# A change to a kernel

A Trainium2 kernel in raw Bass for eight cores. Each change is traced through the code before it is run; then its result is given, and at the end why.

## The reference

~~~python
import numpy as np
import jax
import jax.numpy as jnp
def _softmax(x, axis=-1):
    return jax.nn.softmax(x, axis=axis)
def _gelu(x):
    return jax.nn.gelu(x, approximate=True)
def _silu(x):
    return jax.nn.silu(x)
def _sigmoid(x):
    return jax.nn.sigmoid(x)
def _layernorm(x, axis=-1, eps=1e-5):
    m = jnp.mean(x, axis=axis, keepdims=True)
    v = jnp.var(x, axis=axis, keepdims=True)
    return (x - m) / jnp.sqrt(v + eps)
def _scatter_add(tgt, idx, src, axis=0):
    return tgt.at[idx].add(src)
def _segment_sum(src, seg, n):
    return jax.ops.segment_sum(src, seg, n)
kernel_name = 'mk_prb_d1_jaxref_1024_1d85bb'
def setup_inputs(seed: int = 0):
    np.random.seed(seed)
    _w = jnp.asarray
    def _L0_attn_setup():
        import jax, jax.numpy as jnp
        import numpy as np
        B, T, DM, H, D = (2, 4096, 1024, 16, 64)
        HD = H * D
        PHASE_SCALE = 10.0
        def _multiscale_phasors(num_heads, head_dim):
            d = np.arange(head_dim, dtype=np.float32) / head_dim
            base = 10000.0 ** (-d)
            head_scale = 2.0 ** (-np.arange(num_heads, dtype=np.float32))
            return jnp.asarray(2.0 * np.pi * head_scale[:, None] * base[None, :], dtype=jnp.float32)
        def _holo_fused_step(v, binder, probe):
            mem = jnp.cumsum(v * binder, axis=1)
            t = v.shape[1]
            scale = jnp.sqrt(jnp.arange(1, t + 1, dtype=jnp.float32))[None, :, None, None]
            return jnp.real(mem * probe) / scale
        key = jax.random.key(seed)
        k0, k1, k2, k3 = jax.random.split(key, 4)
        x = jax.random.normal(k0, (B, T, DM), jnp.float32)
        Wk = jax.random.normal(k1, (DM, HD), jnp.float32) / np.float32(np.sqrt(DM))
        Wv = jax.random.normal(k2, (DM, HD), jnp.float32) / np.float32(np.sqrt(DM))
        Wo = jax.random.normal(k3, (HD, DM), jnp.float32) / np.float32(np.sqrt(HD))
        gate = jnp.full((H, 2), 0.5, jnp.float32)
        freqs = _multiscale_phasors(H, D)
        return {'x': x, 'Wk': Wk, 'Wv': Wv, 'Wo': Wo, 'gate': gate, 'freqs': freqs}
    _L0_attn_in = _L0_attn_setup()
    def _L0_ffn_setup():
        import jax, jax.numpy as jnp
        import numpy as np
        NUM_EXPERTS = 8
        N_EMBD = 1024
        D_FF = 4 * N_EMBD
        B, S = (4, 2048)
        key = jax.random.key(seed)
        ks = jax.random.split(key, 6)
        x = jax.random.normal(ks[0], (B, S, N_EMBD), dtype=jnp.float32)
        gate_w = jax.random.normal(ks[1], (N_EMBD, NUM_EXPERTS), dtype=jnp.float32) * 0.02
        w1 = jax.random.normal(ks[2], (NUM_EXPERTS, N_EMBD, D_FF), dtype=jnp.float32) * 0.02
        b1 = jnp.zeros((NUM_EXPERTS, D_FF), dtype=jnp.float32)
        w2 = jax.random.normal(ks[3], (NUM_EXPERTS, D_FF, N_EMBD), dtype=jnp.float32) * 0.02
        b2 = jnp.zeros((NUM_EXPERTS, N_EMBD), dtype=jnp.float32)
        return {'x': x, 'gate_w': gate_w, 'w1': w1, 'b1': b1, 'w2': w2, 'b2': b2}
    _L0_ffn_in = _L0_ffn_setup()
    _d = {
        "L0_attn_x": _L0_attn_in["x"],
        "L0_attn_Wk": _L0_attn_in["Wk"],
        "L0_attn_Wv": _L0_attn_in["Wv"],
        "L0_attn_Wo": _L0_attn_in["Wo"],
        "L0_attn_gate": _L0_attn_in["gate"],
        "L0_attn_freqs": _L0_attn_in["freqs"],
        "L0_ffn_gate_w": _L0_ffn_in["gate_w"],
        "L0_ffn_w1": _L0_ffn_in["w1"],
        "L0_ffn_b1": _L0_ffn_in["b1"],
        "L0_ffn_w2": _L0_ffn_in["w2"],
        "L0_ffn_b2": _L0_ffn_in["b2"],
    }
    _x0 = _d["L0_attn_x"]
    _d["L0_attn_x"] = jax.random.normal(jax.random.fold_in(jax.random.key(seed), 1), (4, 4096, 1024), dtype=_x0.dtype)
    del _x0
    return _d
def reference(L0_attn_x, L0_attn_Wk, L0_attn_Wv, L0_attn_Wo, L0_attn_gate, L0_attn_freqs, L0_ffn_gate_w, L0_ffn_w1, L0_ffn_b1, L0_ffn_w2, L0_ffn_b2):
    def _L0_attn_ref(x, Wk, Wv, Wo, gate, freqs):
        import jax, jax.numpy as jnp
        import numpy as np
        B, T, DM, H, D = (2, 4096, 1024, 16, 64)
        HD = H * D
        PHASE_SCALE = 10.0
        def _multiscale_phasors(num_heads, head_dim):
            d = np.arange(head_dim, dtype=np.float32) / head_dim
            base = 10000.0 ** (-d)
            head_scale = 2.0 ** (-np.arange(num_heads, dtype=np.float32))
            return jnp.asarray(2.0 * np.pi * head_scale[:, None] * base[None, :], dtype=jnp.float32)
        def _holo_fused_step(v, binder, probe):
            mem = jnp.cumsum(v * binder, axis=1)
            t = v.shape[1]
            scale = jnp.sqrt(jnp.arange(1, t + 1, dtype=jnp.float32))[None, :, None, None]
            return jnp.real(mem * probe) / scale
        Bb, Tt, _ = x.shape
        k_real = (x @ Wk).reshape(Bb, Tt, H, D)
        v = (x @ Wv).reshape(Bb, Tt, H, D).astype(jnp.complex64)
        k = jnp.exp(1j * (k_real * PHASE_SCALE))
        t = jnp.arange(Tt, dtype=jnp.float32)
        rotors = jnp.exp(1j * (t[:, None, None] * freqs))[None]
        out_pos = _holo_fused_step(v, rotors, jnp.conj(rotors))
        k_shifted = jnp.roll(k, 1, axis=1).at[:, 0].set(0.0)
        out_assoc = _holo_fused_step(v, jnp.conj(k_shifted), k)
        g_pos = gate[:, 0][None, None, :, None]
        g_assoc = gate[:, 1][None, None, :, None]
        out = out_pos * g_pos + out_assoc * g_assoc
        return out.reshape(Bb, Tt, HD) @ Wo
    def _L0_ffn_ref(x, gate_w, w1, b1, w2, b2):
        import jax, jax.numpy as jnp
        import numpy as np
        NUM_EXPERTS = 8
        N_EMBD = 1024
        D_FF = 4 * N_EMBD
        B, S = (4, 2048)
        Bb, Ss, D = x.shape
        x_flat = x.reshape(-1, D)
        router_logits = x_flat @ gate_w
        router_probs = jax.nn.softmax(router_logits, axis=-1)
        expert_idx = jnp.argmax(router_probs, axis=-1)
        expert_w = jnp.take_along_axis(router_probs, expert_idx[:, None], axis=1)[:, 0]
        out = jnp.zeros_like(x_flat)
        for e in range(NUM_EXPERTS):
            h = jax.nn.gelu(x_flat @ w1[e] + b1[e], approximate=False)
            y = h @ w2[e] + b2[e]
            sel = expert_idx == e
            out = out + jnp.where(sel, expert_w, 0.0)[:, None] * y
        return out.reshape(Bb, Ss, D)
    x = L0_attn_x
    xn = _layernorm(x, axis=-1)
    x = x + _L0_attn_ref(xn, L0_attn_Wk, L0_attn_Wv, L0_attn_Wo, L0_attn_gate, L0_attn_freqs) + _L0_ffn_ref(xn, L0_ffn_gate_w, L0_ffn_w1, L0_ffn_b1, L0_ffn_w2, L0_ffn_b2)
    return x
~~~

## The kernel

This version passes the check below. Parts that the changes do not touch are left out, as marked.

~~~python
import contextlib
import numpy as np
import ml_dtypes
import concourse.bass as bass
import concourse.mybir as mybir
from concourse.bass_utils import run_bass_kernel_spmd
F32 = mybir.dt.float32
BF16 = mybir.dt.bfloat16
I32 = mybir.dt.int32
AF = mybir.ActivationFunctionType
ALU = mybir.AluOpType
AX = mybir.AxisListType
P = 128
KT = 8
DM = KT * P
NCT = 32
DFF = NCT * P
NE = 8
NLT = 16
TOWN = NLT * P
RT = 96
CAP = 3 * RT
XROWS = NE * CAP
LAST = (NE - 1) * CAP
CH = 512
LR = 256
NRING = 6
NCS = 3
NRES = 13
NYG = 4
MAGIC = 12582912.0
INV_2PI = 0.15915493667125702
C1 = 6.28125
C2 = 0.0019353071795864769
PI_LO = 3.1415925025939941
# ... lines 36 to 38 left out
class Line:
    def __init__(self, sem):
        self.sem, self.n, self.q = sem, 0, []
    def op(self, fn, *toks):
        self.n += 1
        self.q.append((toks, fn, self.sem, 1))
        return (self.sem, self.n)
    def quiet(self, fn, *toks):
        self.q.append((toks, fn, None, 0))
    def dma(self, slot, fn, *toks):
        slot.n += 16
        self.q.append((toks, fn, slot.sem, 16))
        return (slot.sem, slot.n)
    def run(self, eng):
        seen = {}
        for toks, fn, sem, step in self.q:
            for tok in toks:
                if tok is not None and seen.get(id(tok[0]), 0) < tok[1]:
                    seen[id(tok[0])] = tok[1]
                    eng.wait_ge(tok[0], tok[1])
# ... lines 59 to 64 left out
    def tok(self):
        return (self.sem, self.n)
def build_program():
    nc = bass.Bass("TRN2", target_bir_lowering=False)
    ein = lambda nm, shp, dt=F32: nc.dram_tensor(nm, shp, dt, kind="ExternalInput")
    xown = ein("xown", [TOWN, DM])
# ... lines 71 to 82 left out
    y_d = nc.dram_tensor("ys", [1 + LAST, DM], BF16)
    ym_d = nc.dram_tensor("ym", [1 + XROWS, DM], BF16)
# ... lines 85 to 87 left out
    def sb(nm, cols, dt=F32, off=None):
        size = cols * (4 if dt in (F32, I32) else 2)
        if off is None:
            off = at[0]
            at[0] += (size + 31) // 32 * 32
        return nc.alloc_sbuf_tensor_at(nm, [P, cols], dt, offset=off), off
    wks, final_off = sb("wks", KT * DM, BF16)
    wvs, _ = sb("wvs", KT * DM, BF16)
    rot, _ = sb("rot", KT * 2 * LR)
# ... lines 97 to 104 left out
    resf = [sb("resf%d" % i, DM, F32, final_off + 2 * KT * DM + 4096 * i)[0]
# ... lines 106 to 112 left out
    xsT, xsT_off = sb("xsT", KT * CAP, BF16)
    yT, yT_off = sb("yT", KT * CAP, BF16)
    iot = sb("iot", CAP, F32, yT_off)[0]
# ... lines 116 to 119 left out
    pth = sb("pth", KT * LR, F32, pp_off)[0]
    pn = sb("pn", KT * LR, F32, cs_off)[0]
    lgT = sb("lgT", CH, F32, cs_off + 4 * KT * LR)[0]
    r1 = at[0]
    z = [sb("z%d" % k, KT * CH, BF16)[0] for k in range(4)]
    yg = [sb("yg%d" % k, DM, BF16)[0] for k in range(NYG)]
    fxn = yg[2:]
    poh = [sb("poh%d" % i, CAP, BF16, r1 + 24576 + 2 * CAP * i)[0] for i in range(NLT)]
    assert 2 * CAP * NLT <= 8192 + 4096
# ... lines 129 to 131 left out
    cf, _ = sb("cfs", 640)
    cb, _ = sb("cbs", 384, BF16)
    gws = cf[:, 576:640]
    tau, tau_off = sb("tau_s", LR)
    one, _ = sb("one", 8)
    st, _ = sb("st", 2 * 12)
    mv, _ = sb("mv", 2 * 4)
    al, _ = sb("al", KT * 8)
    cpos, _ = sb("cpos", KT * 2)
    cas, _ = sb("cas", KT * 2)
# ... lines 142 to 150 stand in the diff
    wtok, _ = sb("wtok", NLT)
    wall, _ = sb("wall", NLT)
    pall, _ = sb("pall", NLT)
    ball, _ = sb("ball", NLT)
    base, _ = sb("base", 1)
    flag, _ = sb("flag", 2, I32)
    gidx, _ = sb("gidx", NLT, I32)
    idx, _ = sb("idx", 3 * NE, I32)
# ... lines 159 to 162 left out
    idh, _ = sb("idh", 3 * NE)
    zrow, _ = sb("zrow", 64, BF16)
    assert at[0] <= nc.sbuf_usable_end, at[0]
    ident = cf[:, 0:128]
    FC, GP, GA, RS, BM, PC, TR, TI, DESC, EC = 128, 136, 144, 152, 168, 169, 170, 176, 192, 200
    B1, B2 = 208, 464
    identb = cb[:, 0:128]
    trib = cb[:, 128:256]
    onesb = cb[:, 256:384]
    ps = lambda nm: es.enter_context(nc.psum_tensor(nm, [P, CH], F32))
    yb = [ps("yb%d" % k) for k in range(4)]
    wb = [ps("wb%d" % k) for k in range(4)]
    bank_free = [()] * 4
    bank_at = [0]
    def bank():
        k = bank_at[0] % 4
        bank_at[0] += 1
        return k, wb[k], bank_free[k]
    sem = lambda nm: es.enter_context(nc.semaphore(nm))
    T, V, S = Line(sem("t")), Line(sem("v")), Line(sem("s"))
    Y, G = Line(sem("y")), Line(sem("g"))
# ... lines 184 to 188 left out
    d_io, d_wkv, d_wo, d_xs, d_ys = [slot(n) for n in ("io", "wkv", "wo", "xs", "ys")]
    d_ring = [slot("ring%d" % k) for k in range(NRING)]
    d_rf = [slot("rf%d" % k) for k in range(NRES)]
    d_out = [slot("out%d" % k) for k in range(NRES)]
    d_yg = [slot("yg%d" % k) for k in range(NYG)]
    d_z, d_wt, d_w7, d_og, d_fin = [slot(n) for n in ("z", "wt", "w7", "og", "fin")]
    def ap(t, off, dims):
        return bass.AP(t, off, dims)
    t_set = Y.dma(d_set, lambda e: e.dma_start(cf[:], cf_d[:, :]))
    t_set = Y.dma(d_set, lambda e: e.dma_start(cb[:], cb_d[:, :]))
    t_set = Y.dma(d_set, lambda e: e.dma_start(
        tau[:], ap(tau_d, 0, [[0, P], [1, LR]])))
    for k, val in enumerate((MAGIC, PI_HALF, 0.0, 1e-5)):
        V.op(lambda e, k=k, val=val: e.memset(one[:, k:k + 1], val))
# ... lines 203 to 209 stand in the diff
        Y.dma(d_z, lambda e, t_=t_: e.dma_start(
            ap(t_, 0, [[64, 16], [1, 64]]), zrow[0:16, :]), t_ini)
    def load_iota(*toks):
        return Y.dma(d_io, lambda e: e.dma_start(
# ... lines 214 to 230 stand in the diff
    t = V.op(lambda e: e.tensor_scalar(col(1), col(0), INV_2PI, MAGIC, ALU.mult, ALU.add), t)
    t = V.op(lambda e: e.tensor_scalar(col(1), col(1), MAGIC, None, ALU.subtract), t)
    t = V.op(lambda e: e.scalar_tensor_tensor(col(2), col(1), -C1, col(0), ALU.mult, ALU.add), t)
    t = V.op(lambda e: e.scalar_tensor_tensor(col(2), col(1), -C2, col(2), ALU.mult, ALU.add), t)
    t_a = V.op(lambda e: e.tensor_scalar(col(2), col(2), PI_LO, -PI_LO, ALU.min, ALU.max), t)
    t_al2 = [None]
    def rotor_sines():
        t1 = S.op(lambda e: e.activation(rv3(0), rv3(1), AF.Abs), t_r[0])
        t2 = S.op(lambda e: e.activation(col(3), col(2), AF.Abs), t_a)
        S.op(lambda e: e.activation(rv3(0), rv3(0), AF.Sin, bias=c_half, scale=-1.0), t1, t_ini)
        S.op(lambda e: e.activation(rv3(1), rv3(1), AF.Sin))
        S.op(lambda e: e.activation(col(4), col(3), AF.Sin, bias=c_half, scale=-1.0), t2)
        t_al = S.op(lambda e: e.activation(col(5), col(2), AF.Sin))
        t_al2[0] = V.op(lambda e: e.tensor_scalar(col(6), col(5), -1.0, None, ALU.mult), t_al)
        carry_t[0] = t_al2[0]
# ... lines 246 to 249 left out
    w3 = lambda t_: ap(t_, 0, [[KT * DM, P], [DM, KT], [1, DM]])
    wsrc = lambda t_: ap(t_, 0, [[DM, P], [DM * P, KT], [1, DM]])
    pieces = []
    for e_ in range(NE):
        for q in range(8):
            pieces.append((ap(w1, e_ * DM * DFF + (q % 2) * 4 * P * DFF + (q // 2) * DM,
                              [[DFF, P], [DFF * P, 4], [1, DM]]), 4, DM))
        for h in range(2):
            for q in range(4):
                pieces.append((ap(w2, e_ * DFF * DM + q * KT * P * DM + h * CH,
# ... lines 260 to 275 left out
    fx_free = [None] * 2
# ... lines 277 to 306 left out
    def rows_own(i, t_nf):
        k3 = i % 3
        t_b = S.op(lambda e: e.activation(xnb[k3][:], xnf[i % 2][:], AF.Identity),
                   t_nf, xr_free[k3])
        xr_free[k3] = Y.dma(d_xr[k3], lambda e: e.dma_start(
            xr_d[i * P:(i + 1) * P, :], xnb[k3][:]), t_b)
        return t_b
    def turn_own(i, t_nf):
        s2 = i % 2
        got = []
        for h in range(2):
            kb, b, free = bank()
            for a in range(4):
# ... lines 320 to 322 left out
                if a < 3:
                    T.quiet(f, t_nf, t_set, *free)
                else:
                    t_tr = T.op(f)
            got.append((kb, b, t_tr))
        return got
    def put_own(i, got):
        ev = []
        for h, (kb, b, t_tr) in enumerate(got):
            dst = ap(xn32, 4 * h * CH + (i % 4) * P, [[KT * CH, P], [CH, 4], [1, P]])
            t_f = S.op(lambda e, d=dst, b=b: e.activation(
                d, ap(b, 0, [[CH, P], [P, 4], [1, P]]), AF.Identity), t_tr, xn32_free[0])
# ... lines 335 to 344 stand in the diff
                b[0:NE, c], gws[:, kt * NE:(kt + 1) * NE],
# ... lines 346 to 359 stand in the diff
            b, c = lgp(i)
            lg_t[i] = T.op(lambda e, b=b, c=c, i=i: e.transpose(
                b[:, c:c + NE], lgT[0:NE, (i % 4) * P:(i % 4 + 1) * P], cf[0:NE, 0:NE]), t_c)
        if i0 < 12:
            lgT_free[0] = lg_t[i]
    def row8(t_, off, n):
        return ap(t_, off, [[64, P], [1, n], [0, NE]])
    def slots(cols, first, t, below=XROWS):
        n = cols.stop - cols.start
        q = lambda k: rd4[:, k * n:(k + 1) * n]
        V.op(lambda e: e.tensor_scalar(q(0), pall[:, cols], first, None, ALU.subtract), t)
        t = V.op(lambda e: e.tensor_scalar(q(1), pall[:, cols], first, 0.0,
                                           ALU.subtract, ALU.is_ge))
        t = V.op(lambda e: e.scalar_tensor_tensor(
            q(1), q(0), float(CAP), q(1), ALU.is_lt, ALU.mult), t)
        V.op(lambda e: e.tensor_tensor(q(2), q(0), ball[:, cols], ALU.add))
        t = V.op(lambda e: e.tensor_tensor(wtok[:, cols], wall[:, cols], q(1), ALU.mult), t)
# ... lines 377 to 398 stand in the diff
        l3 = ap(idh, NE - 1, [[3 * NE, RT], [NE, 3]])
        t = V.op(lambda e: e.scalar_tensor_tensor(
            idz[0:RT, :], l3, 0.0, cf[0:RT, TR:TR + 3], ALU.is_equal, ALU.mult), t_idx[0])
        return V.op(lambda e: e.scalar_tensor_tensor(
# ... lines 403 to 470 stand in the diff
    def fh_norm(*fs):
        for f in fs:
            k, t_x = loaded.pop(0)
            fh_k[f] = (k, stats(k, t_x))
        for f in fs:
            fh_k[f] = (fh_k[f][0], rstd(*fh_k[f]))
        for f in fs:
            k, t = fh_k[f]
            nf_t[f] = norm(k, fxn[f % 2], t, fx_free[f % 2])
            pull()
    fh_k, nf_t = {}, {}
    def turn_rows(f):
        s2, ci, tt = f % 2, f // 4, f % 4
        kb, b, free = bank()
        bb = b[:].bitcast(BF16)
        for kt in range(KT):
            fn = lambda e, kt=kt: e.transpose(
                bb[:, kt * P:(kt + 1) * P], fxn[s2][:, kt * P:(kt + 1) * P], identb)
            if kt < KT - 1:
                T.quiet(fn, nf_t[f], t_set, *free)
            else:
                t_tr = T.op(fn)
        fx_free[s2] = t_tr
        dst = ap(chunk_buf(ci), tt * P, [[KT * CH, P], [CH, KT], [1, P]])
        t_e = S.op(lambda e: e.activation(
            dst, bb.rearrange("p (k t) -> p k t", k=KT), AF.Identity),
            t_tr, *buf_free[ci % 2 if ci < 4 else 0])
        bank_free[kb] = (t_e,)
        x_ready[ci] = (t_e,)
# ... lines 500 to 509 left out
    sin_t, cos_t, rneg_t, v_t, body_t = {}, {}, {}, {}, {}
    z_t = {}
    t_wkv = [None]
    def kv(s):
        ci, j, sl = s // 8, s % 8, s % NCS
        src = chunk_buf(ci)
        toks = []
        banks = []
        for w_ in (wks, wvs):
            kb, b, free = bank()
# ... lines 520 to 531 left out
        free = body_t.get(s - NCS)
# ... lines 533 to 535 left out
        bank_free[k0] = (t_u,)
        v_t[s] = S.op(lambda e: e.activation(vb[sl][:], b1[:], AF.Identity), toks[1])
        bank_free[k1] = (v_t[s],)
# ... lines 539 to 552 left out
        t2 = V.op(lambda e: e.tensor_scalar(m2[:, 3:4], re, nsa(j), None, ALU.mult))
# ... lines 554 to 565 left out
    def sums(s):
# ... lines 567 to 585 left out
        t_e = assoc(1)
        t_e = V.op(lambda e: e.tensor_tensor(
            cas[:, 2 * j:2 * j + 2], cas[:, 2 * j:2 * j + 2], m4[:], ALU.add), t_e)
        carry_t[0] = t_e
        body_t[s] = t_e
# ... lines 591 to 595 left out
    def outs(s):
        c, j, sl = s // 8 - 4, s % 8, s % NCS
        t = edge(s)
        W = 4 * CH
# ... lines 600 to 613 left out
        t_b = V.op(lambda e: e.tensor_tensor(a3, v3, bind, ALU.mult), t)
# ... lines 615 to 622 left out
        t_a = scan(3 * CH, CH, cas[:, 2 * j + 1:2 * j + 2], t_b)
        t = rotate(j, pp[:, CH + LR - 1:CH + LR], pp[:, 2 * CH - 1:2 * CH], t0)
        last = ap(pp, 3 * CH - 1, [[W, P], [CH, 2]])
        carry_t[0] = V.op(lambda e: e.tensor_copy(cas[:, 2 * j:2 * j + 2], last), t_a)
        t1 = V.op(lambda e: e.scalar_tensor_tensor(
            p3, p3, cf[:, GP + j:GP + j + 1], r3, ALU.mult, ALU.mult), t)
        t2 = V.op(lambda e: e.scalar_tensor_tensor(
            a3, a3, cf[:, GA + j:GA + j + 1], probe, ALU.mult, ALU.mult), carry_t[0])
        body_t[s] = t2
        q2 = lambda off: ap(pp, off, [[W, P], [CH, 2], [1, LR]])
        t1 = V.op(lambda e: e.tensor_tensor(q2(0), q2(0), q2(LR), ALU.add), t1)
        t2 = V.op(lambda e: e.tensor_tensor(
            pp[:, 2 * CH:3 * CH], pp[:, 2 * CH:3 * CH], pp[:, 3 * CH:4 * CH], ALU.add), t2)
        z_t[(c, j)] = V.op(lambda e: e.tensor_tensor(
            ap(z[c], j * CH, [[KT * CH, P], [LR, 2], [1, LR]]), q2(0),
            ap(pp, 2 * CH, [[W, P], [LR, 2], [1, LR]]), ALU.add), t2)
# ... lines 639 to 646 left out
        next(parts)
        if s < 64:
            rneg(s, t_u)
        next(parts)
    t_wo = [None]
    rf_t, out_t, yg_t = {}, {}, {}
    def load_wo():
# ... lines 654 to 661 stand in the diff
        for j in range(KT):
            fn = lambda e, j=j: e.matmul(
                b[:], z[c][:, j * CH + tt * P:j * CH + (tt + 1) * P],
                wos[:, j * DM + h * CH:j * DM + (h + 1) * CH],
                start=(j == 0), stop=(j == KT - 1))
            if j < KT - 1:
                T.quiet(fn, t_wo[0], z_t[(c, j)], *free)
            else:
                t_m = T.op(fn, z_t[(c, j)])
        q = resf[k][:, h * CH:(h + 1) * CH]
        t_a = V.op(lambda e: e.scalar_tensor_tensor(
# ... lines 673 to 689 stand in the diff
    xs_t = {}
    xsr_free = [()]
    xsT_free = [None]
    def load_xs(e_):
        for a in range(3):
            xs_t[e_] = G.dma(d_xs, lambda e, a=a: e.indirect_dma_start(
                out=xsr[0:RT, a * DM:(a + 1) * DM], out_offset=None, in_=xr_d[:, :],
                in_offset=bass.IndirectOffsetOnAxis(
                    ap=idx[0:RT, a * NE + e_:a * NE + e_ + 1], axis=0)),
                t_idx[0], *[d.tok() for d in d_xr], *xsr_free[0])
    xsT_t = {}
    def turn_xs(e_):
        for k0 in range(0, KT, 3):
            ks = range(k0, min(KT, k0 + 3))
            kb, b, free = bank()
            bb = b[:].bitcast(BF16)
            for kt in ks:
                for a in range(3):
                    fn = lambda e, kt=kt, a=a, bb=bb, k0=k0: e.transpose(
                        bb[:, (kt - k0) * CAP + a * RT:(kt - k0) * CAP + (a + 1) * RT],
                        xsr[0:RT, a * DM + kt * P:a * DM + (kt + 1) * P], cb[0:RT, 0:RT])
                    if kt == ks[-1] and a == 2:
                        t_m = T.op(fn)
                    else:
                        T.quiet(fn, xs_t[e_], *free)
            m = len(ks)
            t_s = S.op(lambda e, k0=k0, m=m, bb=bb: e.activation(
                xsT[:, k0 * CAP:(k0 + m) * CAP], bb[:, 0:m * CAP], AF.Identity),
                t_m, xsT_free[0])
            bank_free[kb] = (t_s,)
        xsr_free[0] = (t_m,)
        xsT_t[e_] = t_s
# ... lines 722 to 726 left out
    def stage1(e_, at_ct):
        for q in range(4):
            n = e_ * 16 + 2 * q
            for a in range(8):
                ct = 8 * q + a
                kb, b, free = bank()
                for kt in range(KT):
# ... lines 734 to 742 left out
                    else:
                        t_m = T.op(fn, ring_tok[n + 1])
# ... lines 745 to 755 left out
    def y_rows(e_, h):
        for a in range(3):
            kb, b, free = bank()
# ... lines 759 to 779 left out
    def stage2(e_, at_kc):
        for h in range(2):
            for kc in range(NCT):
                n = e_ * 16 + 8 + h * 4 + kc // 8
                k = n % NRING
                for d in range(4):
                    fn = lambda e, d=d, kc=kc, k=k: e.matmul(
                        yb[d][:, 0:CAP],
                        ring[k][:, (kc % 8) * CH + d * P:(kc % 8) * CH + (d + 1) * P],
                        hT[:, kc * CAP:(kc + 1) * CAP], start=(kc == 0), stop=(kc == NCT - 1))
                    if kc == NCT - 1 or (d == 3 and kc % 8 == 7):
                        t_m = T.op(fn, ring_tok[n], h_t[kc])
                        if kc == NCT - 1:
                            yd_t[d] = t_m
                    else:
                        T.quiet(fn, ring_tok[n], h_t[kc], yb_free[d] if kc == 0 else None)
                if kc % 8 == 7:
                    feed(t_m)
                if kc == NCT - 1:
                    for d in range(4):
                        m = 4 * h + d
                        yT_t[h] = S.op(lambda e, d=d, m=m: e.activation(
                            yT[:, m * CAP:(m + 1) * CAP], yb[d][:, 0:CAP], AF.Identity,
                            bias=cf[:, B2 + e_ * KT + m:B2 + e_ * KT + m + 1]),
                            yd_t[d], yTr_t.get(h))
                        yb_free[d] = yT_t[h]
                for fn in at_kc.get(h * NCT + kc, ()):
                    fn()
        hT_free[0] = t_m
    yd_t = {}
    og_t = [None, None]
    def weights_last():
        kb, b, free = bank()
        t = T.op(lambda e: e.transpose(b[0:NLT, 0:P], wtok[:], ident), t_gi[0], *free)
        t = S.op(lambda e: e.activation(wtT[0:NLT, :], b[0:NLT, 0:P], AF.Identity), t)
        bank_free[kb] = (t,)
        t = Y.dma(d_wt, lambda e: e.dma_start(ap(wt_d, 0, [[P, NLT], [1, P]]), wtT[0:NLT, :]), t)
        for a in range(3):
            og_t[0] = G.dma(d_w7, lambda e, a=a: e.indirect_dma_start(
                out=w7[0:RT, a:a + 1], out_offset=None, in_=wt_d[:, :],
                in_offset=bass.IndirectOffsetOnAxis(
                    ap=idx[0:RT, a * NE + NE - 1:a * NE + NE], axis=0)), t)
    def fetch_last():
        for a in range(3):
            og_t[1] = G.dma(d_og, lambda e, a=a: e.indirect_dma_start(
                out=resf[a][0:RT, :], out_offset=None, in_=out_d[:, :],
                in_offset=bass.IndirectOffsetOnAxis(
                    ap=idx[0:RT, a * NE + NE - 1:a * NE + NE], axis=0)),
                *[d.tok() for d in d_out])
    def last_rows(h):
        for a in range(3):
            kb, b, free = bank()
            bb = b[:].bitcast(BF16)
            for d in range(4):
                fn = lambda e, d=d, a=a, bb=bb: e.transpose(
                    bb[0:RT, d * P:(d + 1) * P],
                    yT[:, (4 * h + d) * CAP + a * RT:(4 * h + d) * CAP + (a + 1) * RT], identb)
                if d < 3:
                    T.quiet(fn, yT_t[h], *free)
                else:
                    t_m = T.op(fn)
            q = resf[a][0:RT, h * CH:(h + 1) * CH]
            t_v = V.op(lambda e, a=a, bb=bb, q=q: e.scalar_tensor_tensor(
                q, bb[0:RT, 0:CH], w7[0:RT, a:a + 1], q, ALU.mult, ALU.add), t_m, *og_t)
            bank_free[kb] = (t_v,)
            if h == 1:
                G.dma(d_fin, lambda e, a=a: e.indirect_dma_start(
                    out=out_d[:, :], out_offset=bass.IndirectOffsetOnAxis(
                        ap=idl[0:RT, a:a + 1], axis=0),
                    in_=resf[a][0:RT, :], in_offset=None,
                    bounds_check=TOWN - 1, oob_is_err=False), t_v)
    for _ in range(4):
        pull()
    t_io[0] = load_iota()
    st_t = {}
    def begin(n):
        if n < NLT:
            k, t_x = loaded.pop(0)
            st_t[n] = (k, stats(k, t_x))
    def end(n):
        if n < NLT:
# ... lines 861 to 863 left out
    evs, turning = {}, None
    groups = {3: (0, 4), 7: (4, 4), 11: (8, 4), 14: (12, 3), 15: (15, 1)}
    def group(i):
        i0, n = groups[i]
        return logits(i0, n, [t for k in range(i0, i0 + n) for t in evs[k]])
    for i in range(NLT):
        k, t = st_t[i]
        t_nf = norm(k, xnf[i % 2], t, *nf_free[i % 2])
        pull()
        begin(i + 1)
        got = turn_own(i, t_nf)
        t_b = rows_own(i, t_nf)
        nf_free[i % 2] = (t_b, got[1][2])
        end(i + 1)
# ... lines 878 to 913 stand in the diff
    W = lambda a, b: [lambda i=i, h=h: wo_part(i, h) for i in range(a, b) for h in range(2)]
    US = lambda a, b: [U(s) for s in range(a, b)]
# ... lines 916 to 922 stand in the diff
        2: mix(US(24, 28), OS(0)),
        3: US(34, 38),
# ... lines 925 to 931 stand in the diff
        1: [L(14), U(18), L(15), U(19), two, weights_last] + US(20, 24),
        2: US(28, 34),
# ... lines 934 to 941 stand in the diff
        for k, x in fixed:
            out.setdefault(k, []).append(x)
        for k, x in enumerate(items):
            out.setdefault((2 * k + 1) * n // (2 * len(items)), []).append(x)
        return out
    for e_ in range(NE):
        fix = []
        if e_ > 0:
            fix.append((2, lambda e_=e_: (y_rows(e_ - 1, 1), store_y(e_ - 1, y_d))))
        if e_ + 1 < NE:
            fix.append((9, lambda e_=e_: load_xs(e_ + 1)))
        stage1(e_, spread(first[e_], NCT, fix))
        if e_ + 1 < NE:
            fix = [(NCT + 5, lambda e_=e_: y_rows(e_, 0)),
# ... lines 956 to 963 stand in the diff
        yb_free[:] = [None] * 4
        for x in (h_t, yT_t, yr_t, yTr_t, ring_tok, rf_t, out_t, yg_t):
            x.clear()
        ring_at[0] = 0
        xsr_free[0] = ()
        t_idx[0], fx_free[:] = None, [None] * 2
        all_ = slice(0, NLT)
        t = V.op(lambda e: e.tensor_scalar(base[:], base[:], float(CAP), None, ALU.add))
# ... lines 972 to 978 stand in the diff
        def load_out(i):
            rf_t[i] = Y.dma(d_rf[i % NRES], lambda e: e.dma_start(
                resf[i % NRES][:], out_d[i * P:(i + 1) * P, :]), out_t.get(i - NRES))
        for i in range(NRES):
            load_out(i)
        for _ in range(NRING):
            feed()
        for e_ in range(NE):
            load_xs(e_)
            turn_xs(e_)
            stage1(e_, {})
            stage2(e_, {NCT + 5: [lambda e_=e_: y_rows(e_, 0)]})
# ... lines 991 to 997 stand in the diff
    all_slots = ([d_set, d_io, d_wkv, d_wo, d_xs, d_ys, d_z, d_wt, d_w7, d_og, d_fin]
                 + d_xt + d_xr + d_rw + d_ring + d_rf + d_out + d_yg)
    def flush():
        done = [d.tok() for d in d_out + [d_fin] if d.n]
        with nc.Block() as block:
            @block.tensor
            def _(e):
                T.run(e)
# ... lines 1006 to 1009 left out
            def _(e):
                S.run(e)
            @block.gpsimd
            def _(e):
                G.run(e)
                for tok in done:
                    e.wait_ge(*tok)
            @block.sync
            def _(e):
                Y.run(e)
                for tok in done:
                    e.wait_ge(*tok)
# ... lines 1022 to 1049 left out
def host_inputs(core, x_full, Wk, Wv, Wo, gate, freqs, gate_w, w1, b1, w2, b2):
# ... lines 1051 to 1056 left out
    cf = np.zeros((P, 640), f32)
# ... lines 1058 to 1099 left out
~~~

## The check

Each version is built for the chip and then run in the instruction-level simulator with its race detector on. The run must end, and the outputs must be finite and agree with the reference within bounds. A version can fail by a data race, a semaphore race, a deadlock, NaN or inf, wrong values, a read of memory that it has not written, or a refusal by the build. The simulator fills memory that was never written with NaN and refuses most reads of bytes that still belong to an earlier tile. The race detector takes semaphore waits and drains, with what follows from them, as order. Queue order serves between TensorE's matmuls and transposes, except in the row-tile case below; on another engine it does not order a compute instruction's write after an earlier compute instruction's read, whatever the distance. It also counts as data races, when nothing orders them, two engines on one PSUM bank and 32-partition quadrant, reads included; two matmuls from different row tiles of one tiling mode into one bank and quadrant; and two Pool instructions in which different Q7 cores both read or both write the same 16 partitions, the cores being counted from each operand's start partition. A wait on an engine's compute instruction covers its earlier compute instructions. Most reads of SBUF or PSUM bytes last written under another tensor's name are refused, padding included.

## Change 1, to the kernel above

~~~diff
--- before.py
+++ after.py
@@ -142,9 +142,9 @@
     bnd, _ = sb("bnd", KT * 2)
     m2, _ = sb("m2", 4)
     m4, _ = sb("m4", 2)
-    ra, rb, rc, rm = [sb("r%s" % c, 12 * NE, F32, xsT_off + 384 * k)[0]
+    ra, rb, rc, rm = [sb("r%s" % c, NLT * NE, F32, xsT_off + 512 * k)[0]
                       for k, c in enumerate("abcm")]
-    ohb, inc, car = [sb("r%s" % c, 12 * NE, BF16, xsT_off + 1536 + 192 * k)[0]
+    ohb, inc, car = [sb("r%s" % c, NLT * NE, BF16, xsT_off + 2048 + 256 * k)[0]
                      for k, c in enumerate("oic")]
     ohp, _ = sb("ohp", NLT * 2 * NE, BF16)
     rd4, _ = sb("rd4", 64)
@@ -203,7 +203,9 @@
     V.op(lambda e: e.memset(cpos[:], 0.0))
     V.op(lambda e: e.memset(cas[:], 0.0))
     V.op(lambda e: e.memset(bnd[:], 0.0))
-    V.op(lambda e: e.memset(rm[:], 1.0))
+    t = V.op(lambda e: e.memset(rm[:], 1.0))
+    V.op(lambda e: e.memset(ap(rm, 0, [[NLT * NE, P], [12, NE]]), 0.0), t)
+    V.op(lambda e: e.memset(ap(rm, 12 * NE, [[NLT * NE, P], [4, NE]]), 0.0), t)
     t_ini = V.op(lambda e: e.memset(zrow[:], 0.0))
     c_magic, c_half, c_zero = one[:, 0:1], one[:, 1:2], one[:, 2:3]
     for t_ in (y_d, ym_d):
@@ -214,17 +216,20 @@
             iot[:], ap(io_d, 0, [[0, P], [1, CAP]])), *toks)
     rv3 = lambda half: ap(rot, half * LR, [[KT * 2 * LR, P], [2 * LR, KT], [1, LR]])
     t_r = [None]
-    def rotor(j):
-        q = slice(j * LR, (j + 1) * LR)
-        r = rot[:, (2 * j + 1) * LR:(2 * j + 2) * LR]
-        t = V.op(lambda e: e.tensor_scalar(
-            pth[:, q], tau[:], cf[:, FC + j:FC + j + 1], None, ALU.mult), t_set)
+    def rotor(j0, n):
+        q = slice(j0 * LR, (j0 + n) * LR)
+        r = ap(rot, (2 * j0 + 1) * LR, [[KT * 2 * LR, P], [2 * LR, n], [1, LR]])
+        w3_ = lambda t_: ap(t_, j0 * LR, [[KT * LR, P], [LR, n], [1, LR]])
+        for j in range(j0, j0 + n):
+            t = V.op(lambda e, j=j: e.tensor_scalar(
+                pth[:, j * LR:(j + 1) * LR], tau[:], cf[:, FC + j:FC + j + 1], None, ALU.mult),
+                t_set)
         t = V.op(lambda e: e.tensor_scalar(
             pn[:, q], pth[:, q], INV_2PI, MAGIC, ALU.mult, ALU.add), t)
         t = V.op(lambda e: e.tensor_scalar(pn[:, q], pn[:, q], MAGIC, None, ALU.subtract), t)
         t = V.op(lambda e: e.scalar_tensor_tensor(
-            r, pn[:, q], -C1, pth[:, q], ALU.mult, ALU.add), t)
-        t = V.op(lambda e: e.scalar_tensor_tensor(r, pn[:, q], -C2, r, ALU.mult, ALU.add), t)
+            r, w3_(pn), -C1, w3_(pth), ALU.mult, ALU.add), t)
+        t = V.op(lambda e: e.scalar_tensor_tensor(r, w3_(pn), -C2, r, ALU.mult, ALU.add), t)
         t_r[0] = V.op(lambda e: e.tensor_scalar(r, r, PI_LO, -PI_LO, ALU.min, ALU.max), t)
     col = lambda a: al[:, a * KT:(a + 1) * KT]
     t = V.op(lambda e: e.tensor_scalar(col(0), cf[:, FC:FC + KT], float(LR), None, ALU.mult), t_set)
@@ -335,10 +340,10 @@
             bank_free[kb] = (t_f,)
             ev.append(t_f)
         return ev
-    xn32_free, lgT_free = [None], [None]
+    xn32_free, lgT_free, lgT_done = [None], [None], [None]
     lgp = lambda i: (yb[0], i * NE) if i < 12 else (yb[1], (i - 12) * NE)
     def logits(i0, n, ev):
-        kb, b, free = bank()
+        b = yb[3]
         c = slice((i0 % 4) * P, (i0 % 4 + n) * P)
         for kt in range(KT):
             f = lambda e, kt=kt: e.matmul(
@@ -346,14 +351,14 @@
                 xn32[:, kt * CH + c.start:kt * CH + c.stop],
                 start=(kt == 0), stop=(kt == KT - 1))
             if kt < KT - 1:
-                T.quiet(f, *ev, *free)
+                T.quiet(f, *ev, lgT_done[0])
             else:
                 t_l = T.op(f)
         if i0 + n in (4, 8, 12):
             xn32_free[0] = t_l
         t_c = S.op(lambda e: e.activation(lgT[0:NE, c], b[0:NE, c], AF.Identity),
                    t_l, lgT_free[0])
-        bank_free[kb] = (t_c,)
+        lgT_done[0] = t_c
         return i0, n, t_c
     def turn_logits(i0, n, t_c):
         for i in range(i0, i0 + n):
@@ -377,22 +382,22 @@
         t = V.op(lambda e: e.scalar_tensor_tensor(
             q(1), ball[:, cols], float(below), q(1), ALU.is_le, ALU.mult), t)
         return V.op(lambda e: e.tensor_tensor(gidx[:, cols], q(2), q(1), ALU.mult), t)
-    acc = [yb[0], yb[2], yb[3]]
-    def lines_up(i, place, *toks):
-        t = V.op(lambda e: e.tensor_scalar(poh[i][:], iot[:], place, None, ALU.is_equal), *toks)
+    acc = yb[2]
+    def mark(i, place, *toks):
+        return V.op(lambda e: e.tensor_scalar(poh[i][:], iot[:], place, None, ALU.is_equal),
+                    *toks)
+    def lines_up(i, t):
         for a in range(3):
             t_m = T.op(lambda e, a=a: e.matmul(
-                acc[a][0:RT, 0:2 * NE], poh[i][:, a * RT:(a + 1) * RT],
-                ohp[:, i * 2 * NE:(i + 1) * 2 * NE], start=(i == 0), stop=(i == NLT - 1)), t)
+                acc[0:RT, a * 2 * NE:(a + 1) * 2 * NE], poh[i][:, a * RT:(a + 1) * RT],
+                ohp[:, i * 2 * NE:(i + 1) * 2 * NE], start=(i == 0 and a == 0),
+                stop=(i == NLT - 1), skip_group_check=True), t)
         return t_m
     def take_lists(t_m):
-        h = lambda a: idh[0:RT, a * NE:(a + 1) * NE]
-        for a in range(3):
-            t = V.op(lambda e, a=a: e.tensor_scalar(
-                h(a), acc[a][0:RT, NE:2 * NE], float(P), None, ALU.mult), t_m)
-        for a in range(3):
-            t = V.op(lambda e, a=a: e.tensor_tensor(
-                h(a), acc[a][0:RT, 0:NE], h(a), ALU.add), t)
+        part = lambda o: ap(acc, o, [[CH, RT], [2 * NE, 3], [1, NE]])
+        h3 = ap(idh, 0, [[3 * NE, RT], [NE, 3], [1, NE]])
+        t = V.op(lambda e: e.tensor_scalar(h3, part(NE), float(P), None, ALU.mult), t_m)
+        t = V.op(lambda e: e.tensor_tensor(h3, part(0), h3, ALU.add), t)
         t_idx[0] = V.op(lambda e: e.tensor_scalar(
             idx[0:RT, :], idh[0:RT, :], 1.0, 0.0, ALU.subtract, ALU.max), t)
     def last_lists():
@@ -403,68 +408,70 @@
             idl[0:RT, :], l3, 1.0, idz[0:RT, :], ALU.subtract, ALU.add), t)
     t_idx, t_io = [None], [None]
     t_inc = [None]
+    t_e, t_pos = [], {}
     def route(i0, n):
-        W = n * NE
-        t8 = lambda t_: ap(t_, 0, [[12 * NE, P], [NE, n], [1, NE]])
-        by_e = lambda t_: ap(t_, 0, [[12 * NE, P], [1, n], [n, NE]])
+        W, o = n * NE, i0 * NE
+        t8 = lambda t_: ap(t_, o, [[NLT * NE, P], [NE, n], [1, NE]])
+        by_e = lambda t_: ap(t_, o, [[NLT * NE, P], [1, n], [n, NE]])
+        fl = lambda t_: t_[:, o:o + W]
         fix = lambda c: ap(cf, c, [[640, P], [0, n], [1, NE]])
         b, _ = lgp(i0)
         lg = ap(b, 0, [[CH, P], [NE, n], [1, NE]])
         cols = slice(i0, i0 + n)
         t = V.op(lambda e: e.reduce_max(rd4[:, 0:n], lg, axis=AX.X), lg_t[i0 + n - 1])
         t_d = V.op(lambda e: e.tensor_tensor(t8(ra), lg, row8(rd4, 0, n), ALU.subtract), t)
-        t_e = S.op(lambda e: e.activation(rc[:, 0:W], ra[:, 0:W], AF.Exp), t_d)
+        t_e.append(S.op(lambda e: e.activation(fl(rc), fl(ra), AF.Exp), t_d))
         t = V.op(lambda e: e.scalar_tensor_tensor(
             t8(rb), t8(ra), 0.0, fix(DESC), ALU.is_equal, ALU.mult), t_d)
         t = V.op(lambda e: e.reduce_max(rd4[:, 16:16 + n], t8(rb), axis=AX.X), t)
-        t_m = V.op(lambda e: e.memset(ap(rm, 0, [[12 * NE, P], [n, NE]]), 0.0), t_ini, t_inc[0])
         t_o = V.op(lambda e: e.tensor_tensor(
-            by_e(ohb), t8(rb), row8(rd4, 16, n), ALU.is_equal), t, t_m)
+            by_e(ohb), t8(rb), row8(rd4, 16, n), ALU.is_equal), t)
         t_i = V.op(lambda e: e.tensor_tensor_scan(
-            inc[:, 0:W], rm[:, 0:W], ohb[:, 0:W], 0.0, ALU.mult, ALU.add), t_o)
+            fl(inc), fl(rm), fl(ohb), 0.0, ALU.mult, ALU.add), t_o, t_ini)
         kb, b3, free = bank()
-        T.quiet(lambda e: e.matmul(b3[:, 0:W], trib, ohb[:, 0:W], start=True, stop=False),
+        T.quiet(lambda e: e.matmul(b3[:, 0:W], trib, fl(ohb), start=True, stop=False),
                 t_o, *free)
         if i0 > 0:
-            T.quiet(lambda e: e.matmul(b3[:, 0:W], onesb, car[:, 0:W], start=False, stop=False))
-        t_p = T.op(lambda e: e.matmul(b3[:, 0:W], onesb, inc[:, 0:W], start=False, stop=True),
-                   t_i)
+            T.quiet(lambda e: e.matmul(b3[:, 0:W], onesb, fl(car), start=False, stop=False),
+                    t_car[0])
+        t_p = T.op(lambda e: e.matmul(b3[:, 0:W], onesb, fl(inc), start=False, stop=True), t_i)
         o3 = lambda off: ap(ohp, i0 * 2 * NE + off, [[NLT * 2 * NE, P], [2 * NE, n], [1, NE]])
         V.op(lambda e: e.tensor_scalar(o3(0), by_e(ohb), cf[:, PC:PC + 1], None, ALU.mult))
         V.op(lambda e: e.tensor_tensor(
             o3(NE), by_e(ohb), ap(cf, TI + i0, [[640, P], [1, n], [0, NE]]), ALU.mult))
-        t = V.op(lambda e: e.tensor_tensor(ra[:, 0:W], b3[:, 0:W], ohb[:, 0:W], ALU.mult),
-                 t_p, t_e)
+        t = V.op(lambda e: e.tensor_tensor(fl(ra), b3[:, 0:W], fl(ohb), ALU.mult),
+                 t_p, t_e[-1])
         bank_free[kb] = (t,)
         t = V.op(lambda e: e.reduce_sum(pall[:, cols], by_e(ra), axis=AX.X), t)
+        if i0 + n < NLT:
+            m = NLT - n
+            t_car[0] = V.op(lambda e: e.tensor_copy(
+                ap(car, n * NE, [[NLT * NE, P], [m, NE], [1, m]]),
+                ap(inc, n - 1, [[NLT * NE, P], [n, NE], [0, m]])), t_i)
         for i in range(i0, i0 + n):
-            t_m = lines_up(i, pall[:, i:i + 1], t, t_io[0])
-        if i0 + n == NLT:
-            take_lists(t_m)
-        else:
-            m = NLT - n
-            t_inc[0] = V.op(lambda e: e.tensor_copy(
-                ap(car, 0, [[12 * NE, P], [m, NE], [1, m]]),
-                ap(inc, n - 1, [[12 * NE, P], [n, NE], [0, m]])), t_i)
-        t = V.op(lambda e: e.tensor_tensor(t8(rb), ap(ohb, 0, [[12 * NE, P], [1, n], [n, NE]]),
-                                           fix(EC), ALU.mult), t)
-        t1 = V.op(lambda e: e.reduce_sum(rd4[:, 0:n], t8(rc), axis=AX.X), t_e)
-        V.op(lambda e: e.reciprocal(wall[:, cols], rd4[:, 0:n]), t1)
-        t2 = V.op(lambda e: e.reduce_sum(ball[:, cols], t8(rb), axis=AX.X), t)
-        t_gi = slots(cols, 0.0, t2, LAST)
-        if i0 + n == NLT:
-            kb, b4, free = bank()
-            last = lambda t_, w: ap(t_, w - 1, [[12 * NE, P], [w, NE]])
-            T.quiet(lambda e: e.matmul(b4[:, 0:NE], onesb, last(car, n), start=True, stop=False),
-                    *free)
-            t_p = T.op(lambda e: e.matmul(b4[:, 0:NE], onesb, last(inc, n),
-                                          start=False, stop=True))
-            t = V.op(lambda e: e.reduce_max(rd4[:, 0:1], b4[:, 0:NE], axis=AX.X), t_p, t_gi)
-            bank_free[kb] = (t,)
-            last_lists()
-            t_gi = V.op(lambda e: e.tensor_scalar(
-                flag[:, 0:1], rd4[:, 0:1], float(CAP), None, ALU.is_gt), t)
-        return t_gi
+            t_pos[i] = mark(i, pall[:, i:i + 1], t, t_io[0])
+    t_car = [None]
+    def weigh():
+        for i0, n in ((0, 12), (12, 4)):
+            t = V.op(lambda e, i0=i0, n=n: e.tensor_tensor(
+                ap(rb, i0 * NE, [[NLT * NE, P], [NE, n], [1, NE]]),
+                ap(ohb, i0 * NE, [[NLT * NE, P], [1, n], [n, NE]]),
+                ap(cf, EC, [[640, P], [0, n], [1, NE]]), ALU.mult))
+        all8 = lambda t_: ap(t_, 0, [[NLT * NE, P], [NE, NLT], [1, NE]])
+        t1 = V.op(lambda e: e.reduce_sum(rd4[:, 0:NLT], all8(rc), axis=AX.X), *t_e)
+        V.op(lambda e: e.reduce_sum(ball[:], all8(rb), axis=AX.X), t)
+        t2 = V.op(lambda e: e.reciprocal(wall[:], rd4[:, 0:NLT]), t1)
+        t_gi[0] = slots(slice(0, NLT), 0.0, t2, LAST)
+        kb, b4, free = bank()
+        last = lambda t_: ap(t_, 12 * NE + 3, [[NLT * NE, P], [4, NE]])
+        T.quiet(lambda e: e.matmul(b4[:, 0:NE], onesb, last(car), start=True, stop=False), *free)
+        t_p = T.op(lambda e: e.matmul(b4[:, 0:NE], onesb, last(inc), start=False, stop=True),
+                   t_gi[0])
+        last_lists()
+        t = V.op(lambda e: e.reduce_max(rd4[:, 0:1], b4[:, 0:NE], axis=AX.X), t_p)
+        bank_free[kb] = (t,)
+        t_gi[0] = V.op(lambda e: e.tensor_scalar(
+            flag[:, 0:1], rd4[:, 0:1], float(CAP), None, ALU.is_gt), t)
     chunk_buf = lambda ci: (stg if ci in (1, 3) else xT)
     buf_free = {0: (), 1: ()}
     x_ready = {}
@@ -654,8 +661,9 @@
         t_wo[0] = G.dma(d_wo, lambda e: e.dma_start(w3(wos), wsrc(wo)), *buf_free[0])
     def load_x(i):
         k = i % NRES
-        rf_t[i] = Y.dma(d_rf[k], lambda e: e.dma_start(
-            resf[k][:], xown[i * P:(i + 1) * P, :]), body_t[63], out_t.get(i - NRES))
+        if i < NLT:
+            rf_t[i] = Y.dma(d_rf[k], lambda e: e.dma_start(
+                resf[k][:], xown[i * P:(i + 1) * P, :]), body_t[63], out_t.get(i - NRES))
     def wo_part(i, h):
         c, tt, k = i // 4, i % 4, i % NRES
         kb, b, free = bank()
@@ -673,17 +681,26 @@
             q, b[:], cf[:, RS + i:RS + i + 1], q, ALU.mult, ALU.add), t_m, rf_t[i])
         bank_free[kb] = (t_a,)
         if h == 1:
-            add_rows(i, y_d, t_a)
-            if i + NRES < NLT:
-                load_x(i + NRES)
-    def add_rows(i, rows, t_a):
+            rf_t[i] = t_a
+            load_x(i + 4)
+            fetch_rows(i + 2, y_d)
+            if i > 0:
+                add_rows(i - 1)
+            if i == NLT - 1:
+                add_rows(i)
+    def fetch_rows(i, rows):
+        if i < NLT:
+            g = i % NYG
+            yr_at[i] = G.dma(d_yg[g], lambda e: e.indirect_dma_start(
+                out=yg[g][:], out_offset=None, in_=rows[:, :],
+                in_offset=bass.IndirectOffsetOnAxis(ap=gidx[:, i:i + 1], axis=0)),
+                d_ys.tok(), d_z.tok(), t_gi[0], yg_t.get(i - NYG), *fx_free)
+    yr_at = {}
+    def add_rows(i):
         k, g = i % NRES, i % NYG
-        t_g = G.dma(d_yg[g], lambda e: e.indirect_dma_start(
-            out=yg[g][:], out_offset=None, in_=rows[:, :],
-            in_offset=bass.IndirectOffsetOnAxis(ap=gidx[:, i:i + 1], axis=0)),
-            d_ys.tok(), d_z.tok(), t_gi[0], yg_t.get(i - NYG), *fx_free)
         yg_t[i] = V.op(lambda e: e.scalar_tensor_tensor(
-            resf[k][:], yg[g][:], wtok[:, i:i + 1], resf[k][:], ALU.mult, ALU.add), t_g, t_a)
+            resf[k][:], yg[g][:], wtok[:, i:i + 1], resf[k][:], ALU.mult, ALU.add),
+            yr_at[i], rf_t[i])
         out_t[i] = Y.dma(d_out[k], lambda e: e.dma_start(
             out_d[i * P:(i + 1) * P, :], resf[k][:]), yg_t[i])
     t_gi = [None]
@@ -878,36 +895,43 @@
         if turning:
             turn_logits(*turning)
             turning = None
-        if i - 1 in groups:
+        if i - 1 in groups and i < NLT - 1:
             turning = group(i - 1)
         evs[i] = put_own(i, got)
         if i in (1, 4, 7, 9):
             feed(loaded[-1][1])
         if i == 11:
             G.dma(d_wkv, lambda e: e.dma_start(w3(wks), wsrc(wk)), loaded[-1][1])
-        if i == 13:
-            route(0, 12)
-        if 2 <= i < 2 + KT:
-            rotor(i - 2)
+        if i in (4, 8):
+            rotor(i - 4, 4)
+        if i == 12:
+            rotor_sines()
+    route(0, 12)
+    turning = group(14)
     late = group(NLT - 1)
     turn_logits(*turning)
     turn_logits(*late)
+    for i in range(12):
+        lines_up(i, t_pos[i])
     t_wkv[0] = G.dma(d_wkv, lambda e: e.dma_start(w3(wvs), wsrc(wv)))
     fh_norm(0, 1)
+    route(12, 4)
+    for i in range(12, NLT):
+        t_m = lines_up(i, t_pos[i])
+    take_lists(t_m)
+    load_xs(0)
     turn_rows(0)
     turn_rows(1)
-    t_gi[0] = route(12, 4)
+    fh_norm(2, 3)
+    weigh()
     xsT_free[0] = t_gi[0]
     yb_free[:] = [t_gi[0]] * 4
-    load_xs(0)
     for _ in range(NRING - 4):
         feed()
-    rotor_sines()
-    fh_norm(2, 3)
     turn_rows(2)
     turn_rows(3)
+    turn_xs(0)
     fh_norm(4, 5)
-    turn_xs(0)
     U = lambda s: lambda: unit(s)
     L = lambda i, *nxt: lambda: (turn_rows(i), fh_norm(*nxt) if nxt else None)
     O = lambda i: lambda: own_turn(i)
@@ -916,7 +940,7 @@
     OS = lambda c: [O(4 * c + a) for a in range(4)]
     mix = lambda a, b: [x for p in zip(a, b) for x in p]
     two = lambda: (load_rows(0), load_rows(1))
-    load_xs_all = lambda: [load_x(i) for i in range(NRES)]
+    load_x4 = lambda: ([load_x(i) for i in range(4)], fetch_rows(0, y_d), fetch_rows(1, y_d))
     first = {
         0: mix(US(0, 4), [L(4), L(5, 6, 7), L(6), L(7, 8, 9)]),
         1: US(12, 16) + [L(12), U(16), L(13, 14, 15), U(17)],
@@ -925,7 +949,7 @@
         4: US(41, 45),
         5: US(49, 53),
         6: US(57, 61),
-        7: W(0, 11),
+        7: [load_x4] + W(0, 8),
     }
     second = {
         0: US(4, 8) + [L(8), L(9, 10, 11), U(8), L(10), U(9), L(11, 12, 13), U(10), U(11)],
@@ -934,8 +958,8 @@
         3: US(38, 40) + OS(1) + US(40, 41),
         4: US(45, 48) + OS(2) + US(48, 49),
         5: US(53, 56) + OS(3) + US(56, 57),
-        6: US(61, 64) + [load_wo, U(64), load_xs_all],
-        7: W(11, 16),
+        6: US(61, 64) + [load_wo, U(64)],
+        7: W(8, 16),
     }
     def spread(items, n, fixed=()):
         out = {}
@@ -956,8 +980,8 @@
                    (20, lambda e_=e_: turn_xs(e_ + 1))]
             stage2(e_, spread(second[e_], 2 * NCT, fix))
         else:
-            stage2(e_, spread(second[e_], NCT - 4, [(NCT, fetch_last),
-                                                    (NCT + 16, lambda: last_rows(0))]))
+            stage2(e_, spread(second[e_], NCT, [(NCT + 6, fetch_last),
+                                                    (NCT + 20, lambda: last_rows(0))]))
     last_rows(1)
     def more():
         bank_free[:] = [()] * 4
@@ -972,7 +996,7 @@
         t_gi[0] = slots(all_, base[:, 0:1], t)
         t_i = load_iota()
         for i in range(NLT):
-            t_m = lines_up(i, rd4[:, i:i + 1], t_gi[0], t_i)
+            t_m = lines_up(i, mark(i, rd4[:, i:i + 1], t_gi[0], t_i))
         take_lists(t_m)
         xsT_free[0], hT_free[0] = t_idx[0], t_m
         yb_free[:] = [t_idx[0]] * 4
@@ -991,7 +1015,8 @@
             y_rows(e_, 1)
             store_y(e_, ym_d)
         for i in range(NLT):
-            add_rows(i, ym_d, rf_t[i])
+            fetch_rows(i, ym_d)
+            add_rows(i)
             if i + NRES < NLT:
                 load_out(i + NRES)
     lines = [T, V, S, Y, G]
~~~

### Trace

1. Hunks in order, without judgement.
- `ra..rm` grow to 128 fp32 columns at `xsT_off + 512*k`; `ohb, inc, car` to 128 bf16 columns from +2048.
- `rm` is set to 1.0, with zeros at the group starts written at setup.
- `rotor(j0, n)` works on four columns of `pth`, `pn` and `rot`.
- `logits` uses `yb[3]` and `lgT_done` in place of a rotating bank.
- `acc` becomes `yb[2]` alone; `mark` is split from `lines_up`; `take_lists` is 3-D.
- `route` keeps per-group slices, and `weigh` collects the weight arithmetic.
- `load_x` is bounded; `fetch_rows` is split from `add_rows`.
- The schedule moves `rotor_sines`, `route(0, 12)`, `group(14)`, `load_xs(0)` and `turn_xs(0)`. `load_x4` replaces `load_xs_all`, at the head of `first[7]`. The tail positions and `more` follow.

2. Overlay space. Four fp32 arrays take 4*512 = 2048 bytes and three bf16 arrays 3*256 = 768, in all 2816. `xsT` has 8*288*2 = 4608 bytes, so they fit. `turn_xs(0)` writes `xsT` after `xsT_free[0] = t_gi[0]`, the flag op at the end of `weigh`, which follows `t_p`, the last TensorE read of `inc` and `car`.

3. Scan mask. Group (0,12) is expert-major, with starts at 12e for e = 0..7; group (12,4) occupies 96..127, with starts at 96+4e. The two zero memsets hit exactly those, and each trails the 1.0 fill (the first waits on `t`, and the second follows it on the same queue after that wait). The scan waits on `t_o`, a later V count than `t_ini`, which covers them.

4. Rotors. `rotor(0, 4)` writes `pth` 0..1023, and `pn` waits on the fourth product, which covers the others. `r` begins at 256 and steps 512 for n = 4, so it ends inside 2048; `rotor(4, 4)` begins at 2304. `rotor_sines` at i = 12 waits on `t_r[0]` from i = 8. Its in-place second `Sin` follows a wait on `t1`, the reader of that half. This closes.

5. Could `logits` collide in `yb[3]`? Groups (0,4), (4,4) and (8,4) cover columns 0..511; (12,3) covers 0..383 and (15,1) 384..511. The first matmul of each waits on `lgT_done[0]`, ScalarE's read of the previous group. `group(15)` therefore waits for the copy of `group(14)`. `lgT` columns 0..383 are rewritten after `lgT_free[0]`, which is `lg_t[11]`. The transposes go to `yb[0]` and `yb[1]`, away from `yb[2]`. No collision is found.

6. One bank for three lists. i=0, a=0 has `start=True`, with output on 96 partitions, hence three quadrants of the whole 2 KiB bank. The Trainium skill's PSUM page says that this clears the bits and that a later matmul without the flag overwrites where they are clear. So a=1 and a=2 at i=0 overwrite columns 16..31 and 32..47; i=1..15 accumulate. The columns are disjoint, so one `first_mm` is enough. `take_lists` reads offsets 8, 24, 40 and then 0, 16, 32, with one PSUM input each time. This is correct.

7. `route` carry. With n=12, m=4, `car` gets 96+4e+k from `inc[11+12e]`. `route(12, 4)` reads `fl(car)`, columns 96..127, after `t_car[0]`. `last` takes 99+4e in both arrays. `ra` is rewritten after `t_e[-1]`, the Exp that read it. `mark` waits on `pall` and the iota, and `lines_up` waits on `t_pos[i]`, which is later than the `ohp` writes. The counts agree.

8. `weigh`. `rb` is overwritten after its last reader, since `t_i` waited on `t_o`, which had waited on that reader. `rd4[:, 0:16]` is summed after both Exps, then read by the reciprocal, and `slots` waits on `t2` before rewriting it. `ball` precedes `t2` on V, so that wait covers it. `slots` with n=16 uses `rd4` 0..47 of 64. `rd4[:, 0:1]` is written last, after `idz` was waited on, which covers the earlier reads of q(0). Nothing is open here.

9. `load_xs(0)` still waits on `t_idx[0]` and all `d_xr` counts. The placement of `xsr` is among the omitted lines, so overlap with a fresh-row buffer cannot be settled.

10. Stage 7 schedule. `first[7]` is `[load_x4] + W(0, 8)`, 1+16 = 17 items, spread over n = 32 at `(2*k + 1)*32 // 34`. Item 0 is at 32//34 = 0, item 1 at 96//34 = 2, item 2 at 160//34 = 4. The fixed item for e_=7 is `(2, ... y_rows(6, 1), store_y(6, y_d))`, so that store is recorded at ct 2. `load_x4` runs at ct 0 and calls `fetch_rows(0, y_d)` and `fetch_rows(1, y_d)`. What does their wait cover?

11. The gather waits on `d_ys.tok()`, and `tok` returns `(self.sem, self.n)` when called. At ct 0, `n` counts the stores of experts 0..5 only, as expert 6's is recorded two steps later. The other tokens are `d_z` (the zero row), `t_gi[0]` (routing), `yg_t.get(-4)`, which is None, and `fx_free` (old transposes). None orders expert 6's rows.

12. Does the old schedule show the same gap? `W(0, 11)` had 22 items: item 1, with the first `add_rows`, sat at 96//44 = 2. `spread` appends fixed items first, so `store_y(6)` came before it. The gather then carried the full count. The change crosses that boundary.

13. Could the store be ordered otherwise? It depends on `y_rows(6, 1)`, which transposes `yT` at ct 2 of stage 7, after the gather's point. The gather's queue is G; its earlier work includes `load_xs(7)`, `load_wo` and the `feed` loads. The Trainium skill's DMA page states that DMAs are ordered only by a wait on the completion semaphore, so a shared queue would not help. No printed token makes the store wait for the gather either. `gidx` admits slots up to `LAST` = 7*288, expert 6's range 1729..2016 included. With 128 tokens in tile 0, and again in tile 1, some are routed to expert 6. The same `y_d` rows are thus read by the gather and written by the store, unordered. The gather may well run first and bring in unwritten NaN rows, a second symptom of the fault.

14. Later fetches. `fetch_rows(2)` sits in `wo_part(0, 1)`, at ct 4, after the store, and has the full count. `fetch_rows(i+2)` needs `yg_t[i-2]`, set in `wo_part(i-1, 1)`, in time. `load_x(i+4)` reuses `resf[0]` at i=9 with `out_t[0]` known. `fetch_last` is at 38, after the item at 31 has issued `add_rows(15)`. `more` fetches after all its stores. These hold.

15. Weighing. The routing, list and PSUM changes hold on the printed lines. The early gather of tiles 0 and 1 lacks the wait for expert 6's store on every schedule, and nothing orders that pair by another path. The forecast is a data race on `y_d`; NaN from unwritten rows is the second possibility.

Verdict before the run: it fails with a data race (chance of passing: 6 in 100).

### Result

The version produced NaN or inf.

~~~text
NonfiniteError: ys has 11264 nan elements, 8.59375% of the runs that the gather moves
~~~

## Trying a fix

Steps 10 to 13 found it. The message's 11264 nan elements are 11 rows of 1024, and 8.59375% is 11 of the 128 rows that one `fetch_rows` gather moves from `ys` (`y_d`) at ct 0, before `store_y(6, y_d)` is recorded.

~~~diff
--- before.py
+++ after.py
@@ -941,5 +941,6 @@
     mix = lambda a, b: [x for p in zip(a, b) for x in p]
     two = lambda: (load_rows(0), load_rows(1))
-    load_x4 = lambda: ([load_x(i) for i in range(4)], fetch_rows(0, y_d), fetch_rows(1, y_d))
+    load_x4 = lambda: [load_x(i) for i in range(4)]
+    fetch2 = lambda: (fetch_rows(0, y_d), fetch_rows(1, y_d))
     first = {
         0: mix(US(0, 4), [L(4), L(5, 6, 7), L(6), L(7, 8, 9)]),
@@ -950,5 +951,5 @@
         5: US(49, 53),
         6: US(57, 61),
-        7: [load_x4] + W(0, 8),
+        7: [load_x4, fetch2] + W(0, 8),
     }
     second = {
~~~

With 18 items, `fetch2` is item 1, at 96//36 = 2, and `spread` puts fixed items first. `d_ys.tok()` then counts expert 6's store. `wo_part(0, 0)` moves to 160//36 = 4 and the last item to 31, so `yr_at[0]` is set before `add_rows(0)`. Expert 6's rows and store come earlier on every line, so no wait cycle appears. The main risk is a fault that the NaN hid, such as the unprinted place of `xsr`. Chance of passing: 83 in 100.

The patched version passed the check.

The run confirms that placing both gathers behind `store_y(6, y_d)` removes the NaN, and it shows no second fault; the patched version was not run on a chip. The patch cures the fault. It gives up the two gathers' early start at ct 0, while the `load_x` calls stay there. Appending the gathers to `fix` at 2, behind the store's entry, would also do.

## Why change 1 failed

The rule is that `d_ys.tok()` returns the count at the time of the call, so a gather is ordered through it only after stores already recorded. This comes from `tok` in the code. Before the change, the first `add_rows` shared position 2 with the store, and `spread` appends fixed items first, which protected it.

A chip would be harmed (not run): the gather would take whatever the DRAM held.

The trace in hindsight. Steps 10 to 13 reached the cause, and the arithmetic of steps 10 to 12 recounts correctly. Step 15 went wrong in the ranking: "The forecast is a data race on `y_d`; NaN from unwritten rows is the second possibility." Step 8 misnames the last reader of `rb`: it is `t_o` itself, not an op that `t_o` had waited on. Its conclusion stands, since `t_i` waited on `t_o`.

Step 13 had the facts to decide otherwise, but said only that the gather "may well run first". The store depends on `y_rows(6, 1)`, which needs `yT` from the end of expert 6's stage 2. The gather needs expert 5's store, the zero row, the routing and old transposes, plus G's earlier `load_xs(7)`, `load_wo` and `feed` loads, the last of which waits for the last matmul of expert 6's stage 2. Its read could therefore come before any write of expert 6's rows, which the simulator holds as NaN, and the message shows that it did. At that moment there is no earlier write for the read to race with.

To carry over. When a schedule change moves a gather whose wait is a running count such as `d_ys.tok()`, check which stores have been recorded at the new position. If one is missing and nothing else orders the pair, compare when the read and the write can run: a read well ahead of the first write shows as NaN before it shows as a race.
